# A change to a kernel

A Trainium2 kernel in Tile. Each change is traced through the code before it is run; then its result is given, and at the end why.

## The inputs

From the reference program:

~~~python
kernel_name = 'mk_macaron_d1_jaxref_r4_e3b5d6'
~~~

The reference program's inputs, by name, type and shape:

~~~text
L0_attn_x: float32 [2, 1024, 512]
L0_attn_Wq: float32 [512, 512]
L0_attn_Wk: float32 [512, 512]
L0_attn_Wv: float32 [512, 256]
L0_attn_Wgk1: float32 [512, 16]
L0_attn_Wgk2: float32 [16, 512]
L0_attn_bgk2: float32 [512]
L0_attn_Wg: float32 [512, 256]
L0_attn_Wnorm: float32 [64]
L0_attn_Wo: float32 [256, 512]
L0_ffn_gate_w: float32 [64, 512]
L0_ffn_mask_up_w: float32 [8, 512, 8]
L0_ffn_gate_proj_w: float32 [8, 352, 512]
L0_ffn_up_proj_w: float32 [8, 352, 512]
L0_ffn_down_proj_w: float32 [8, 512, 352]
L0_ffn_inv_map: int32 [8, 8]
~~~

## The kernel

This version passes the check below. Parts that the changes do not touch are left out, as marked.

~~~python
from contextlib import ExitStack, nullcontext
from itertools import chain, islice, repeat
import concourse.bass as bass
import concourse.tile as tile
from concourse import mybir
from concourse._compat import with_exitstack
from concourse.masks import make_identity
F32 = mybir.dt.float32
F32R = mybir.dt.float32r
I32 = mybir.dt.int32
U32 = mybir.dt.uint32
AF = mybir.ActivationFunctionType
ALU = mybir.AluOpType
AX = mybir.AxisListType
PSUM = bass.MemoryType.PSUM
DRAM = bass.MemoryType.DRAM
P = 128
B, L, D = 2, 1024, 512
NT = B * L
NJ = NT // P
KD = D // P
EPS = 1e-5
H, DK, DV, LOW = 4, 128, 64, 16
CH = 64
TA = 256
NBLK = TA // P
NTA = L // TA
GATE_NORM = 16.0
NE, NG, GS, DI = 64, 8, 8, 352
GC = (DI + P - 1) // P
NC = NG * GC
TF = 512
NTT = TF // P
ENDS = (0, NG - 1)
CAP = 1472
TILES = [min(TF, CAP - i) for i in range(0, CAP, TF)]
NYD = len(TILES) * TF
LROW = 32
RING = 5
UNITS = 3
ITEM = UNITS * D
NSTG = 3
NAT = 14
NEG = -3.0e38
TINY = 2.0 ** -126
ORDER = [0, 2, 1, 3]
@with_exitstack
def macaron_kernel(
    ctx: ExitStack,
    tc: tile.TileContext,
    x: bass.AP,
    w_ffn: bass.AP,
    w_att: bass.AP,
    wgk1: bass.AP,
    wgk2: bass.AP,
    bgk2: bass.AP,
    wnorm: bass.AP,
    gate_wT: bass.AP,
    mask_upT: bass.AP,
    mask_up4: bass.AP,
    inv_map: bass.AP,
    out: bass.AP,
):
    nc = tc.nc
    glob = ctx.enter_context(tc.tile_pool(name="glob", bufs=1))
    ring = ctx.enter_context(tc.tile_pool(name="ring", bufs=RING))
    stgp = ctx.enter_context(tc.tile_pool(name="stg", bufs=NSTG))
    xnp = ctx.enter_context(tc.tile_pool(name="xnp", bufs=4))
    sml = ctx.enter_context(tc.tile_pool(name="sml", bufs=2))
    dram = ctx.enter_context(tc.tile_pool(name="dram", bufs=1, space=DRAM))
    psm = ctx.enter_context(tc.tile_pool(name="psm", bufs=3, space=PSUM))
    psp = ctx.enter_context(tc.tile_pool(name="psp", bufs=1, space=PSUM))
    def ctile(shape, name, dtype=F32):
        return glob.tile(shape, dtype, tag=name, name=name)
    def dtile(shape, name):
        return dram.tile(shape, F32, tag=name, name=name)
    def pm():
        return psm.tile([P, D], F32, tag="m", name="pm")
    def pp():
        return psp.tile([P, D], F32, tag="p", name="pp")
    def py(i, shape, name):
        return psp.tile(shape, F32, tag=f"y{i}", name=name)
    xr = x.rearrange("b (n p) d -> (b n) p d", p=P)
    outr = out.rearrange("b (n p) d -> (b n) p d", p=P)
    X = [ctile([P, D], f"X{j}") for j in range(NJ)]
    for j in range(NTT):
        (nc.scalar if j % 2 else nc.sync).dma_start(X[j], xr[j])
    nc.scalar.preload_act_table_set("exp_and_others")
    xn_d = [dtile([P, 2, KD, TF], f"xn_d{t}") for t in range(NT // TF)]
    sm_d = [[dtile([P, TF], f"sm_d{h}_{t}") for t in range(NT // TF)] for h in range(2)]
    lrow_d = [dtile([TF, NG, LROW], f"lrow_d{t}") for t in range(NT // TF)]
    xnr_d = dtile([NT, D], "xnr_d")
    list_d = [
        {g: dtile([NT, LROW], f"list_d{n}_{g}") for g in range(NG) if g not in ENDS}
        for n in range(2)
    ]
    listed_by = {g: [] for g in range(NG)}
    SYNC = mybir.DependencyInfo(mybir.DependencyClass.Sync, mybir.DependencyReason.DATA)
    y_d = [dtile([NYD, D], f"y_d{i}") for i in range(2)]
    mt_d = {c: dtile([P, 2 * P], f"mt_d{c}") for c in range(NC) if c // GC in ENDS}
    ident = ctile([P, P], "ident")
    make_identity(nc, ident)
# ... lines 103 to 107 left out
    before = ctile([P, P], "before")
# ... lines 109 to 116 left out
    most = ctile([1, 1], "most", I32)
    lrow = ctile([P, NTT, NG, LROW], "lrow", F32R)
    mgw = [ctile([P, D], f"mgw{h}", F32R) for h in range(2)]
    mhalf = ctile([P, NBLK * H], "mhalf")
    nc.gpsimd.memset(mhalf, -0.5)
    class Feeder:
        def __init__(self):
# ... lines 124 to 132 left out
            for u, (kind, n, c, _) in enumerate(self.units):
                key = (kind, n, c)
                if key not in self.first:
                    self.first[key] = u
                    self.order.append(key)
                self.last[key] = u
            self.slots = {}
# ... lines 140 to 143 left out
        def load(self):
            u = self.loaded
            if u >= len(self.units) or u - self.split >= NSTG:
                return
            kind, n, c, i = self.units[u]
            src = w_ffn if kind == "f" else w_att
            t = stgp.tile([P, D], F32, tag="stg", name="stg")
            nc.sync.dma_start(t, src[c][:, i * D : (i + 1) * D])
            self.stg[u] = t
            self.loaded += 1
        def step(self):
            u = self.split
            if u >= len(self.units):
                return False
            kind, n, c, i = self.units[u]
            key = (kind, n, c)
            if self.order.index(key) >= self.retired + RING:
                return False
            while self.loaded <= u:
                self.load()
            if u == self.first[key]:
                self.slots[key] = ring.tile([P, 2 * ITEM], F32R, tag="w", name="w")
# ... lines 166 to 169 left out
            hi = t[:, i * D : (i + 1) * D]
            nc.scalar.copy(hi, s)
            sub = nc.gpsimd if u < UNITS or (u < 15 and i == 2) else nc.vector
            queue = pow_first if sub is nc.gpsimd else norm_first
            with tc.issue_after(queue[0].ins) if u < 15 else nullcontext():
                sub.tensor_tensor(t[:, ITEM + i * D : ITEM + (i + 1) * D], s, hi, ALU.subtract)
            self.split += 1
            return True
        def tick(self, n):
            for _ in range(n):
                if not self.step():
                    break
            for _ in range(NSTG):
                self.load()
        def get(self, kind, n, c):
            key = (kind, n, c)
            while self.split <= self.last[key]:
                assert self.step(), key
            return self.slots[key]
        def retire(self):
            self.retired += 1
# ... lines 191 to 201 left out
    ORDER_ONLY = mybir.DependencyInfo(mybir.DependencyClass.NoSync, mybir.DependencyReason.DATA)
    def in_order(i):
        if tables["last"] is not None:
            tc.add_manual_dep(i.ins, tables["last"].ins.name, ORDER_ONLY, reason="table order")
        tables["last"] = i
    def act(out, in_, func, **kw):
        if tables["on"]:
            need = "sigmoid_and_others" if func == AF.Sigmoid else "natural_log_exp_and_others"
            if tables["set"] != need:
                in_order(nc.scalar.preload_act_table_set(need))
                tables["set"] = need
        i = nc.scalar.activation(out, in_, func, **kw)
        if tables["on"]:
            in_order(i)
        else:
            tables["last"] = i
    def attention_setup():
        for half in range(2):
            nc.gpsimd.dma_start(wn[half * 64 : half * 64 + 64], wnorm.unsqueeze(1))
        gk1 = stgp.tile([P, D], F32, tag="stg", name="gk1")[:, 0 : KD * LOW]
        gk1 = gk1.rearrange("p (k n) -> p k n", n=LOW)
        nc.gpsimd.dma_start(gk1, wgk1.rearrange("(k p) n -> p k n", p=P))
        nc.gpsimd.memset(gk1s.bitcast(F32), 0.0)
        for q in range(3):
            nc.gpsimd.tensor_copy(gk1s[:, :, q * 32 : q * 32 + LOW], gk1)
        nc.gpsimd.tensor_tensor(gk1s[:, :, 96 : 96 + LOW], gk1, gk1s[:, :, 0:LOW], ALU.subtract)
        gk2 = stgp.tile([P, D], F32, tag="stg", name="gk2")
        nc.gpsimd.memset(gk2, 0.0)
        for q in range(4):
            nc.gpsimd.dma_start(gk2[q * 32 : q * 32 + LOW], wgk2)
        for q in (0, 2):
            nc.gpsimd.dma_start(gk2[q * 32 + LOW : q * 32 + LOW + 1], bgk2.unsqueeze(0))
        nc.gpsimd.tensor_copy(gk2s, gk2)
        nc.gpsimd.tensor_tensor(gk2s[64:96], gk2[64:96], gk2s[64:96], ALU.subtract)
    def mm3(dst, lh, ll, rh, rl, start, stop):
        nc.tensor.matmul(dst, lh, rh, start=start, stop=False)
        nc.tensor.matmul(dst, lh, rl, start=False, stop=False)
        nc.tensor.matmul(dst, ll, rh, start=False, stop=stop)
    def layernorm_stats(js, after=None):
        n = len(js)
        st = sml.tile([P, n, 6], F32, tag="ln_st", name="ln_st")
        mv = sml.tile([P, n, 2], F32, tag="ln_mv", name="ln_mv")
        for i, j in enumerate(js):
            st_i = nc.vector.bn_stats(st[:, i], X[j])
            if after is not None:
                tc.add_manual_dep(st_i.ins, after.ins.name, ORDER_ONLY, reason="norm order")
            nc.vector.bn_aggr(mv[:, i], st[:, i])
        ve = sml.tile([P, n], F32, tag="ln_ve", name="ln_ve")
        nc.vector.tensor_scalar(ve, mv[:, :, 1], EPS, None, ALU.add)
        rstd = sml.tile([P, n], F32, tag="ln_rstd", name="ln_rstd")
        pow_end[0] = nc.gpsimd.tensor_tensor(rstd, ve, mhalf[:, :n], ALU.pow)
        return mv, rstd
    def normed_T(j, i, mv, rstd, xh, xl, ps, r, keep=False):
        xn = rt.tile([P, D], F32, tag="b2", name="xn", bufs=2)
# ... lines 256 to 261 left out
        for k in range(KD):
            nc.tensor.transpose(pt[:, k], xn[:, k * P : (k + 1) * P], ident)
        s = slice(i * P, (i + 1) * P)
        nc.scalar.copy(xh[:, :, s], pt)
        nc.vector.tensor_tensor(xl[:, :, s], pt, xh[:, :, s], ALU.subtract)
    rt = ctx.enter_context(tc.tile_pool(name="rt", bufs=1))
    def router_setup(setup, gw, idx_i):
        def stile(shape, name, dtype=F32):
            return setup.tile(shape, dtype, tag=name, name=name)
# ... lines 271 to 289 left out
        nc.vector.tensor_scalar(rmask[:, 9:10], q[:, 0:1], 2.0, None, ALU.is_equal)
        for g in (0, 3):
            for a in range(2):
                nc.vector.tensor_scalar(
                    rmask[:, a * 4 + g : a * 4 + g + 1], q[:, 1:2], float(g), rmask[:, 8 + a : 9 + a],
                    ALU.is_equal, ALU.mult,
                )
        nc.vector.tensor_tensor(fold, ident[:, 0:NE], ident[:, NE : 2 * NE], ALU.add)
        idx = stile([NE, NE], "idx")
        nc.vector.tensor_copy(idx, idx_i)
        neg = stile([NE, NE], "neg")
        nc.vector.tensor_scalar(neg, idx, 0.0, float(NE), ALU.is_lt, ALU.mult)
        nc.vector.tensor_tensor(idx, idx, neg, ALU.add)
        nc.vector.tensor_scalar(idx, idx, 0.0, float(NE - 1), ALU.max, ALU.min)
        nc.vector.tensor_scalar(perm, idx, row[0:NE], None, ALU.is_equal)
    def list_setup():
        nc.gpsimd.memset(before, 1.0)
        nc.gpsimd.affine_select(
            out=before, in_=before, compare_op=ALU.is_ge, fill=0.0, base=-1,
            pattern=[[1, P]], channel_multiplier=-1,
        )
        nc.gpsimd.memset(allones, 1.0)
        nc.gpsimd.memset(count, 0.0)
        nc.gpsimd.memset(lrow.bitcast(F32), 0.0)
        ti = rt.tile([P, 2, NJ], I32, tag="ti", name="ti")
        nc.gpsimd.iota(ti[:, 0], pattern=[[P, NJ]], base=0, channel_multiplier=1)
        nc.gpsimd.iota(ti[:, 1], pattern=[[-P, NJ]], base=NT - 1, channel_multiplier=-1)
        nc.gpsimd.tensor_copy(token, ti[:, 0])
        nc.gpsimd.tensor_copy(from_end, ti[:, 1])
    def rows_setup():
        for h in range(2):
            raw = stgp.tile([P, D], F32, tag="stg", name="raw")
            nc.gpsimd.dma_start(raw, mask_up4[h])
            nc.gpsimd.tensor_copy(mgw[h], raw)
            nc.gpsimd.tensor_tensor(raw, raw, mgw[h], ALU.subtract)
            nc.gpsimd.tensor_scalar(raw, raw, rmask[:, 9:10], None, ALU.mult)
            nc.gpsimd.tensor_scalar(mgw[h], mgw[h], rmask[:, 8:9], None, ALU.mult)
            nc.gpsimd.tensor_tensor(mgw[h], mgw[h], raw, ALU.add)
        zero = stgp.tile([P, D], F32, tag="stg", name="zero")
        nc.gpsimd.memset(zero, 0.0)
        for y in y_d:
            nc.gpsimd.dma_start(y[CAP:NYD], zero[0 : NYD - CAP])
    prep_end = [None]
    def prep(t, res, alloc, each=False):
        js = range(t * NTT, (t + 1) * NTT)
        xh = xnp.tile([P, KD, TF], F32R, tag="xn", name="xh")
        xl = xnp.tile([P, KD, TF], F32R, tag="xn", name="xl")
        res["xn"] = (xh, xl)
        stats = None if each else layernorm_stats(js, prep_end[0])
        yield
        for i, j in enumerate(js):
            mv, rstd = layernorm_stats([j]) if each else stats
            normed_T(j, i, mv, rstd, xh, xl, pm() if each else alloc(), 0 if each else i, True)
            yield
        nc.sync.dma_start(xn_d[t][:, 0], xh.bitcast(F32))
        nc.sync.dma_start(xn_d[t][:, 1], xl.bitcast(F32))
        pl = alloc()
        for n, xx in enumerate((xh, xl)):
            for k in range(KD):
                nc.tensor.matmul(
                    pl, gws[:, k].rearrange("p a e -> p (a e)"), xx[:, k],
                    start=(n == 0 and k == 0), stop=(n == 1 and k == KD - 1),
                )
        lgT = rt.tile([P, TF], F32, tag="b2", name="lgT", bufs=2)
        nc.scalar.copy(lgT, pl)
        yield
        pl = alloc()[:, 0 : NTT * NE].rearrange("p (i e) -> p i e", e=NE)
        for i in range(NTT):
            nc.tensor.matmul(pl[:, i], lgT[:, i * P : (i + 1) * P], fold, start=True, stop=True)
        lg = rt.tile([P, NTT, NE], F32, tag="lg", name="lg")
        nc.vector.tensor_copy(lg, pl)
        yield
        mx = sml.tile([P, NTT, 8], F32, tag="mx", name="mx")
        rest = rt.tile([P, NTT, NE], F32, tag="rest", name="rest")
        for i in range(NTT):
            nc.vector.max(mx[:, i], lg[:, i])
            nc.vector.match_replace(rest[:, i], mx[:, i], lg[:, i], NEG)
        ex = rt.tile([P, NTT, NE], F32, tag="ex", name="ex")
        nc.vector.tensor_tensor(ex, lg, mx[:, :, 0:1].to_broadcast([P, NTT, NE]), ALU.subtract)
        act(ex, ex, AF.Exp)
        yield
        ssum = sml.tile([P, NTT], F32, tag="ssum", name="ssum")
        nc.vector.tensor_reduce(ssum, ex, AX.X, ALU.add)
        rsum = sml.tile([P, NTT], F32, tag="rsum", name="rsum")
# ... lines 374 to 382 left out
        wT = rt.tile([NE, TF], F32, tag="b2", name="wT", bufs=2)
        nc.scalar.copy(wT, pw)
        yield
        pf = alloc()[:, 0 : NTT * NE].rearrange("p (i e) -> p i e", e=NE)
        for i in range(NTT):
            nc.tensor.matmul(pf[:, i], wT[:, i * P : (i + 1) * P], perm, start=True, stop=True)
        fl = rt.tile([P, NTT * NG, GS], F32, tag="lg", name="fl")
        nc.vector.tensor_copy(fl, pf.rearrange("p i (g s) -> p (i g) s", s=GS))
        es = rt.tile([P, NTT * NG, GS], F32, tag="rest", name="es")
        act(es, fl, AF.Exp)
        sc = sml.tile([P, NTT * NG], F32, tag="sc", name="sc")
# ... lines 394 to 399 left out
        gs = sml.tile([P, NTT * NG], F32, tag="gs", name="gs")
        nc.vector.tensor_reduce(gs, es, AX.X, ALU.add)
        em = sml.tile([P, NTT * NG], F32, tag="em", name="em")
# ... lines 403 to 414 left out
        for h in range(2):
# ... lines 416 to 422 left out
            if h == 0:
                sm = res["sm"] = rt.tile([P, TF], F32R, tag="sm", name="sm", bufs=2)
            else:
                sm = rt.tile([P, TF], F32, tag="b2", name="sm", bufs=2)
            nc.scalar.copy(sm, ph)
            nc.sync.dma_start(sm_d[h][t], sm.bitcast(F32))
            yield
    def place(n, t, alloc):
        o = ORDER.index(t) * NTT
        blk = slice(t * NTT, (t + 1) * NTT)
        sel = sml.tile([P, NTT, NG], F32, tag="sel", name="sel")
        nc.vector.tensor_scalar(sel, sh[:, blk], 0.0, None, ALU.is_gt)
# ... lines 435 to 447 left out
        un = sml.tile([P, NTT, NG], F32, tag="un", name="un")
# ... lines 449 to 454 left out
        nc.vector.tensor_copy(place_i[:, blk], place_f[:, blk])
        nc.vector.tensor_scalar(un, place_f[:, blk], float(CAP), None, ALU.min)
        nc.vector.tensor_copy(yrow_i[:, blk], un)
        if t == ORDER[-1]:
            mf = sml.tile([1, 1], F32, tag="mf", name="mf")
# ... lines 460 to 466 left out
    def indirect(**kw):
        i = nc.gpsimd.indirect_dma_start(**kw)
        if indirects[0] is not None:
            tc.add_manual_dep(i.ins, indirects[0].ins.name, ORDER_ONLY, reason="order")
        indirects[0] = i
        return i
    def to_list(n, g, j, rows):
        i = indirect(
            out=list_d[n][g][:, :],
            out_offset=bass.IndirectOffsetOnAxis(ap=place_i[:, j, g : g + 1], axis=0),
            in_=rows, in_offset=None,
        )
        for o in listed_by[g]:
            tc.declare_no_dep(i.ins, o.ins, reason="other rows of the list")
        listed_by[g].append(i)
    def ffn(n, res0, filler, last):
        first = n == 0
        with ExitStack() as es:
            kr = es.enter_context(tc.tile_pool(name=f"kr{n}", bufs=2, reuse_waits="tile"))
            kf = es.enter_context(tc.tile_pool(name=f"kf{n}", bufs=2, reuse_waits="tile"))
            fill = []
            def slot():
                for it, k in fill:
                    for _ in range(k):
                        next(it, None)
            def drain():
                for it, _ in fill:
                    for _ in it:
                        pass
            pend = []
            steps = [0]
            for g in listed_by:
                listed_by[g] = []
            def chunk(w, nt, xh, xl, mt=None, sm=None):
                wk = w.rearrange("p (h u) -> p h u", h=2)
                si = steps[0]
                steps[0] += 1
                s = slice(0, nt)
                for half in range(2):
                    ps = py(2 * si + half, [P, D], "pgu") if first and si < 2 else pm()
                    ps = ps[:, s]
                    for k in range(KD):
                        o = k * 256 + half * P
                        mm3(
                            ps, wk[:, 0, o : o + P], wk[:, 1, o : o + P], xh[:, k, s], xl[:, k, s],
                            k == 0, mt is None and k == KD - 1,
                        )
                    if mt is not None:
                        nc.tensor.matmul(
                            ps, mt[:, half * P : half * P + P], sm, start=False, stop=True
                        )
                    if half == 0:
                        a = kf.tile([P, TF], F32, tag="a", name="a")
                        act(a[:, s], ps, AF.Sigmoid)
                        nc.vector.tensor_tensor(a[:, s], a[:, s], ps, ALU.mult)
                    else:
                        nc.vector.tensor_tensor(a[:, s], a[:, s], ps, ALU.mult)
                        ah = kr.tile([P, TF], F32R, tag="ah", name="ah")
                        nc.scalar.copy(ah[:, s], a[:, s])
                        al = kr.tile([P, TF], F32R, tag="al", name="al")
                        nc.vector.tensor_tensor(al[:, s], a[:, s], ah[:, s], ALU.subtract)
                    slot()
                return ah, al
            def down():
                if not pend:
                    return
                c, w, nt, ah, al, d, retire, end = pend.pop()
                i = c % GC
                if i == 0:
                    d["y"] = [py(b, [P, D], "y") for b in range(NTT)]
                for b in range(NTT):
                    s = slice(b * P, min(nt, (b + 1) * P))
                    mm3(
                        d["y"][b][0 : s.stop - s.start], ah[:, s], al[:, s], w[:, 2 * D : 3 * D],
                        w[:, ITEM + 2 * D : ITEM + 3 * D], i == 0, i == GC - 1,
                    )
                if retire:
                    feeder.retire()
                if i == GC - 1:
                    end(d["y"])
            def run(c, nt, d, mt, retire, end):
                w = feeder.get("f", n, c)
                ah, al = chunk(w, nt, d["xn"][0], d["xn"][1], mt, d.get("sm"))
                down()
                pend.append((c, w, nt, ah, al, d, retire, end))
                slot()
                if c % GC == GC - 1:
                    drain()
                feeder.tick(UNITS)
            def load_mu(kd, h):
                t = [
                    kd.tile([P, D], F32, tag="xr", name=f"mu_{a}", bufs=3 if h == 0 else 2).bitcast(F32R)
                    for a in "hl"
                ]
                src = mu[:, :, h * 32 : h * 32 + 32].rearrange("p k (g s) -> p k g s", s=GS)
                hi, lo = (v.rearrange("p (k g q s) -> p k g q s", g=4, q=4, s=GS) for v in t)
                for q in range(4):
                    nc.vector.tensor_copy(hi[:, :, :, q], src)
                    nc.vector.tensor_tensor(lo[:, :, :, q], src, hi[:, :, :, q], ALU.subtract)
                return t
            def make_mt(c, mus, w):
                g = (c // GC) % 4
                pt = (pm() if c < GC else pp())[:, 0 : 2 * P]
                for i, (a, half) in enumerate(((0, 0), (0, 1), (1, 0))):
                    for k in range(KD):
                        nc.tensor.matmul(
                            pt, mus[a][:, k * P : (k + 1) * P],
                            w[:, half * ITEM + k * 256 : half * ITEM + k * 256 + 256],
                            start=(i == 0 and k == 0), stop=(i == 2 and k == KD - 1),
                        )
                mt = kr.tile([P, 2 * P], F32R, tag="mt", name="mt", bufs=GC)
                nc.scalar.copy(mt, pt)
                lo = kf.tile([P, D], F32, tag="row", name="mtl", bufs=4)[:, 0 : 2 * P]
                nc.vector.tensor_tensor(lo, pt, mt, ALU.subtract)
                nc.vector.tensor_scalar(lo, lo, rmask[:, 4 + g : 5 + g], None, ALU.mult)
                nc.vector.scalar_tensor_tensor(mt, mt, rmask[:, g : g + 1], lo, ALU.mult, ALU.add)
                nc.sync.dma_start(mt_d[c], mt.bitcast(F32))
                return mt
            def load_mt(c):
                mt = kr.tile([P, 2 * P], F32R, tag="mt", name="mt", bufs=GC)
                nc.sync.dma_start(mt.bitcast(F32), mt_d[c])
                return mt
            def load_tile(t, h):
                xh = xnp.tile([P, KD, TF], F32R, tag="xn", name="xh")
                xl = xnp.tile([P, KD, TF], F32R, tag="xn", name="xl")
                nc.sync.dma_start(xh.bitcast(F32), xn_d[t][:, 0])
                nc.sync.dma_start(xl.bitcast(F32), xn_d[t][:, 1])
                sm = rt.tile([P, TF], F32R, tag="sm", name="sm", bufs=2)
                nc.sync.dma_start(sm.bitcast(F32), sm_d[h][t])
                return {"xn": (xh, xl), "sm": sm}
            def add_dense(g, t):
                def end(y):
                    for b in range(NTT):
                        j = t * NTT + b
                        nc.vector.scalar_tensor_tensor(
                            X[j], y[b], sh[:, j, g : g + 1], X[j], ALU.mult, ALU.add
                        )
                        if g == ENDS[-1]:
                            last(j)
                return end
            def load_list(g, t):
                d = {}
                for i in range(NTT):
                    j = t * NTT + i
                    if i == 0:
                        lr = kr.tile([P, NTT, LROW], F32, tag="lr", name="lr")
                        nc.sync.dma_start(
                            lr, lrow_d[t].rearrange("(i p) g c -> g p i c", p=P)[g]
                        )
                    to_list(n, g, j, lr[:, i])
                    yield
            def lists(g):
                return chain.from_iterable(load_list(g, t) for t in ORDER)
            def paced(steps, at):
                for i in range(at[-1] + 1):
                    for _ in range(at.count(i)):
                        next(steps, None)
                    yield
            def bring(g, j, d, ks):
                h, q = divmod(g, 4)
                nt = TILES[j]
                lt = ks.tile([P, NTT, LROW], F32R, tag="lt", name="lt")
                ld = nc.sync.dma_start(
                    lt.bitcast(F32),
                    list_d[n][g][j * TF : (j + 1) * TF].rearrange("(b p) c -> p b c", p=P),
                )
                for i in listed_by[g]:
                    tc.add_manual_dep(ld.ins, i.ins.name, SYNC, reason="list")
                ids = sml.tile([P, NTT], I32, tag="ids", name="ids")
                nc.gpsimd.tensor_copy(ids, lt.bitcast(F32)[:, :, 3 * GS])
                part = slice(q * LROW, q * LROW + LROW)
                xr = {}
                def gather(b):
                    xr[b] = ks.tile([P, D], F32, tag="xr", name="xr", bufs=3)
                    indirect(
                        out=xr[b][:, :], out_offset=None, in_=xnr_d[:, :],
                        in_offset=bass.IndirectOffsetOnAxis(ap=ids[:, b : b + 1], axis=0),
                    )
                def masked(b):
                    ps = pm()
                    nc.tensor.matmul(
                        ps, lm[part, b * P : (b + 1) * P], mgw[h][part], start=True, stop=True
                    )
                    nc.vector.tensor_tensor(xr[b], xr[b], ps, ALU.add)
                def turn(b):
                    s = slice(b * P, min(nt, (b + 1) * P))
                    m = s.stop - s.start
                    pt = pp().rearrange("p (k s) -> p k s", k=KD)
                    for k in range(KD):
                        nc.tensor.transpose(
                            pt[:, k, 0:m], xr[b][0:m, k * P : (k + 1) * P], ident[0:m, 0:m]
                        )
                    nc.scalar.copy(xh[:, :, s], pt[:, :, 0:m])
                    nc.vector.tensor_tensor(xl[:, :, s], pt[:, :, 0:m], xh[:, :, s], ALU.subtract)
                yield
                gather(0)
                gather(1)
                pl = pp()
                for b in range(NTT):
                    nc.tensor.matmul(
                        pl[0:LROW, b * P : (b + 1) * P], lt[:, b], identr, start=True, stop=True
                    )
                lm = ks.tile([P, TF], F32R, tag="lm", name="lm", bufs=1)
                nc.scalar.copy(lm[part], pl[0:LROW])
                xh = xnp.tile([P, KD, TF], F32R, tag="xn", name="xh")
                xl = xnp.tile([P, KD, TF], F32R, tag="xn", name="xl")
                d["xn"] = (xh, xl)
                yield
                yield
                masked(0)
                gather(2)
                yield
                for b in range(NTT):
                    if b + 1 < NTT:
                        masked(b + 1)
                    turn(b)
                    if b + 3 < NTT:
                        gather(b + 3)
                    yield
            def store_y(g, j):
                def end(y):
                    for b in range(NTT):
                        r = j * TF + b * P
                        m = min(P, TILES[j] - b * P)
                        yb = kf.tile([P, D], F32, tag="yb", name="yb", bufs=NTT)
                        nc.scalar.copy(yb[0:m], y[b][0:m])
                        nc.sync.dma_start(y_d[g % 2][r : r + m], yb[0:m])
                return end
            def add_list(g):
                todo = []
                for t in ORDER:
                    for i in range(NTT):
                        j = t * NTT + i
                        yg = kf.tile([P, D], F32, tag="row", name="yg", bufs=4)
                        indirect(
                            out=yg[:, :], out_offset=None, in_=y_d[g % 2][:, :],
                            in_offset=bass.IndirectOffsetOnAxis(ap=yrow_i[:, j, g : g + 1], axis=0),
                        )
                        todo.append((j, yg))
                        if len(todo) > 3:
                            add(g, *todo.pop(0))
                        yield
                while todo:
                    add(g, *todo.pop(0))
                    yield
            def add(g, j, yg):
                nc.vector.scalar_tensor_tensor(
                    X[j], yg, sh[:, j, g : g + 1], X[j], ALU.mult, ALU.add
                )
            def overflow():
                TO = 2 * P
                with tc.If(nc.values_load(most[0:1, 0:1], min_val=0, max_val=NT) > CAP), \
                        tc.tile_pool(name=f"ov{n}", bufs=1) as ov:
                    so = ov.tile([P, NJ, NG], F32, name="so")
                    nc.vector.scalar_tensor_tensor(so, place_f, float(CAP), sh, ALU.is_ge, ALU.mult)
                    w = [kf.tile([P, D], F32, tag="row", name="w", bufs=4) for _ in range(UNITS)]
                    mc = kf.tile([P, D], F32, tag="row", name="mc", bufs=4)
                    mc = mc.rearrange("p (k c) -> p k c", k=KD)
                    mt = ov.tile([P, 2 * P], F32, name="mt")
                    rows = ov.tile([P, 1], F32, name="rows")
                    xs, xl = (
                        [
                            kf.tile([P, D], F32, tag="yb", name="xo", bufs=NTT)
                            .rearrange("p (k s) -> p k s", s=TO)
                            for _ in range(2)
# ... lines 732 to 734 left out
                    sm = rt.tile([P, TF], F32, tag="b2", name="sm", bufs=2)[:, 0:TO]
                    a = kf.tile([P, TF], F32, tag="a", name="a")[:, 0:TO]
                    for c in range(GC, NC - GC):
                        g = c // GC
                        h, q = divmod(g, 4)
                        if c % GC == 0:
                            nc.vector.tensor_scalar(
                                rows, rgroup, float(q), rmask[:, 8:9], ALU.is_equal, ALU.mult
# ... lines 743 to 758 left out
                        for i in range(NT // TO):
                            t, o = divmod(i * TO, TF)
                            nc.sync.dma_start(sm, sm_d[h][t][:, o : o + TO])
                            for k in range(2):
                                xk = slice(2 * k, 2 * k + 2)
                                nc.sync.dma_start(xs[k], xn_d[t][:, 0, xk, o : o + TO])
                                nc.sync.dma_start(xl[k], xn_d[t][:, 1, xk, o : o + TO])
# ... lines 766 to 780 left out
                            for b in range(TO // P):
# ... lines 782 to 789 left out
                                )
            sparse = [(g, j) for g in range(1, NG - 1) for j in range(len(TILES))]
            data = dict(res0)
            ks_stack = ExitStack()
            ks = ks_stack.enter_context(tc.tile_pool(name=f"ks{n}", bufs=2, reuse_waits="tile"))
            if first:
                with tc.issue_after(norm_first[0].ins):
                    mus = load_mu(ks, 0)
            mts = {}
            listed = paced(lists(2), [0, 2, 4, 6, 9, 11, 13, 15, 18, 19, 20, 21, 22, 23, 24, 25])
            for i, t in enumerate(ORDER):
                d, data = data, {}
                del fill[:]
                if i == 0:
                    fill.append((place(n, t, pp), 2))
                if i + 1 < len(ORDER):
                    fill.append((chain(prep(ORDER[i + 1], data, pp), place(n, ORDER[i + 1], pp)), 2))
                else:
                    fill.append((bring(1, 0, data, ks), 1))
                if i:
                    fill.append((islice(listed, 3 * GC), 1))
                for c in range(GC):
                    if first and i == 0:
                        mts[c] = make_mt(c, mus, feeder.get("f", n, c))
                        for j in range(ORDER[c + 1] * NTT, (ORDER[c + 1] + 1) * NTT):
                            nc.sync.dma_start(X[j], xr[j])
                    elif i == 0:
                        mts[c] = load_mt(c)
                    if first and i == 1 and c == 0:
                        with tc.issue_after(pow_end[0].ins):
                            rows_setup()
                    run(c, TF, d, mts[c], i == len(ORDER) - 1, add_dense(0, t))
            def last_mt(c):
                cc = (NG - 1) * GC + c
                mts[c] = make_mt(cc, mus, feeder.get("f", n, cc)) if first else load_mt(cc)
            LISTED = [0, 1, 2, 3, 6, 9, 12, 15, 18, 20, 21, 22, 23, 24, 25, 26]
            for i, (g, j) in enumerate(sparse):
                d, data = data, {}
                del fill[:]
                if i + 1 < len(sparse):
                    fill.append((bring(*sparse[i + 1], data, ks), 1))
                if j == 0:
                    added = chain(repeat(None, 4), add_list(g - 1) if g > 1 else iter(()))
                    listed = iter(())
                    if g + 2 < NG - 1:
                        listed = paced(lists(g + 2), LISTED)
                fill.append((islice(added, 3 * GC if j < len(TILES) - 1 else None), 1))
                fill.append((islice(listed, 3 * GC), 1))
                if first and (g, j) == (1, 1):
                    with tc.issue_after(pow_end[0].ins):
                        attention_setup()
                if i == len(sparse) - 1:
                    data = load_tile(ORDER[0], 1)
                    ks_stack.close()
                    if first:
                        kd = es.enter_context(tc.tile_pool(name="kd", bufs=1, reuse_waits="tile"))
                        mus = load_mu(kd, 1)
                for c in range(GC):
                    if i == len(sparse) - 1 and c:
                        last_mt(c - 1)
                    run(g * GC + c, TILES[j], d, None, j == len(TILES) - 1, store_y(g, j))
            overflow()
            g = NG - 1
            last_mt(GC - 1)
            added = paced(
                add_list(g - 1), [4, 4, 5, 5, 6, 6, 7, 8, 9, 10, 11, 12, 13, 14, 15, 16, 17, 18, 19]
            )
            for i, t in enumerate(ORDER):
                d, data = data, {}
                del fill[:]
                fill.append((islice(added, 3 * GC), 1))
                if i + 1 < len(ORDER):
                    data = load_tile(ORDER[i + 1], 1)
                else:
                    fill.append((filler, 1))
                for c in range(GC):
                    run(g * GC + c, TF, d, mts[c], i == len(ORDER) - 1, add_dense(g, t))
            down()
    groups = [(b, g) for g in range(NTA) for b in range(B)]
    def blocks(n):
        b, g = groups[n]
        return [(b * L + g * TA) // P + i for i in range(NBLK)]
    atiles = {}
    def front(n):
        js = blocks(n)
        mv, rstd = layernorm_stats(js)
        xt = xnp.tile([P, 2, KD, TA], F32R, tag="xn", name="xt")
        d = atiles[n] = {"xt": xt}
        yield
# ... lines 879 to 888 left out
        lr = sml.tile([P, TA], F32R, tag="lr", name="lr")
# ... lines 890 to 893 left out
    def attention(filler):
        with ExitStack() as es:
            aw = es.enter_context(tc.tile_pool(name="aw", bufs=1, reuse_waits="tile"))
            ka = es.enter_context(tc.tile_pool(name="ka", bufs=2, reuse_waits="tile"))
            cmask = aw.tile([P, P], F32, tag="cmask", name="cmask")
            nc.gpsimd.memset(cmask, 1.0)
            nc.gpsimd.affine_select(
                out=cmask, in_=cmask, compare_op=ALU.is_ge, fill=0.0, base=0,
                pattern=[[1, P]], channel_multiplier=-1,
            )
            reset = aw.tile([P, TA // CH, CH], F32, tag="reset", name="reset")
# ... lines 905 to 907 left out
            at_sb = [aw.tile([P, NBLK, P], F32, tag=f"at{i}", name=f"at{i}") for i in range(2)]
            off_sb = [aw.tile([P, NBLK, 2], F32, tag=f"off{i}", name=f"off{i}") for i in range(2)]
# ... lines 910 to 912 left out
            def unit(u):
                w = feeder.get("a", 0, u // UNITS)
                o = (u % UNITS) * D
                return w[:, o : o + D], w[:, ITEM + o : ITEM + o + D]
            state = {}
            hd = {}
            nn = len(groups)
            nm = nn * H
            def kt_(name, tag, bufs, shape=(P, TA)):
                return ka.tile(list(shape), F32, tag=tag, name=name, bufs=bufs)
            def zgates(m):
# ... lines 924 to 931 left out
                nc.scalar.activation(ta, pz, AF.Abs)
                nc.vector.tensor_scalar(kd, pz, 0.0, None, ALU.min)
                act(ta, ta, AF.Exp, scale=-1.0)
                act(ta, ta, AF.Ln, bias=1.0)
# ... lines 936 to 949 left out
            def qk(m, a):
# ... lines 951 to 953 left out
                for k in range(KD):
                    wh, wl = unit(a * KD + k)
                    s = slice(h * DK, (h + 1) * DK)
                    mm3(ps, wh[:, s], wl[:, s], xt[:, 0, k], xt[:, 1, k], k == 0, k == KD - 1)
                d = hd[m]
                if a == 0:
                    nc.vector.scalar_tensor_tensor(d["qe"], ps, DK ** -0.5, d["qe"], ALU.mult, ALU.mult)
                else:
                    nc.vector.tensor_tensor(d["kd"], d["kd"], ps, ALU.mult)
            def vg(n, i):
# ... lines 964 to 969 left out
                ps = pm()
                s = slice(i * P, (i + 1) * P)
                for k in range(KD):
                    wh, wl = unit(2 * KD + k)
                    mm3(ps, xt[:, 0, k, s], xt[:, 1, k, s], wh, wl, k == 0, k == KD - 1)
                nc.scalar.copy(d["vg"][:, i].rearrange("p a d -> p (a d)"), ps)
            def gate(n):
                d = atiles[n]
                sg = kt_("sg", "sg", 1, (P, NBLK, H * DV))
                act(sg, d["sg"], AF.Sigmoid)
                nc.vector.tensor_tensor(d["sg"], d["sg"], sg, ALU.mult)
            def scores(m):
# ... lines 982 to 985 left out
                kt = kt_("kt", "kt", 2, (P, NBLK, P))
                nc.scalar.copy(kt, pt)
                d["kt"] = kt
                pa = py(2, [P, NBLK, P], "pa")
                for i in range(NBLK):
                    s = slice(i * P, (i + 1) * P)
                    nc.tensor.matmul(pa[:, i], d["kd"][:, s], d["qe"][:, s], start=True, stop=True)
                at = at_sb[m % 2]
# ... lines 994 to 997 left out
            def states(m):
# ... lines 999 to 1008 left out
                for i in range(NBLK):
                    so = state.get((b, h))
                    sn = kt_("st", f"st{b}{h}", 2, (P, DV))
                    if so is None:
                        nc.vector.tensor_copy(sn, ps[:, i])
                    else:
                        nc.vector.tensor_scalar(
                            sp[:, i], so[0], so[1], d["ee"][:, i, 0:1], ALU.mult, ALU.mult
# ... lines 1017 to 1038 left out
            def norm(n):
                t = atiles[n]
                po = t["o"].rearrange("p i d -> p (i d)")
                sq = rt.tile([P, D], F32, tag="b2", name="sq", bufs=2)
                nc.scalar.activation(sq, po, AF.Square)
                ms = sml.tile([P, NBLK * H], F32, tag="ms", name="ms")
                nc.vector.tensor_reduce(ms, sq.rearrange("p (a d) -> p a d", d=DV), AX.X, ALU.add)
                nc.vector.tensor_scalar(ms, ms, 1.0 / DV, EPS, ALU.mult, ALU.add)
                r = sml.tile([P, NBLK * H], F32, tag="rs", name="rs")
# ... lines 1048 to 1056 left out
            def outT(n):
                t = atiles[n]
                pt = py(2, [P, D], "pot") if n == nn - 1 else pm()
                pt = pt.rearrange("p (i a s) -> p i a s", i=NBLK, a=2)
                for i in range(NBLK):
                    for a in range(2):
                        nc.tensor.transpose(pt[:, i, a], t["sg"][:, i, a * P : (a + 1) * P], ident)
                oh = ka.tile([P, NBLK, 2, P], F32R, tag="oh", name="oh", bufs=1)
                ol = ka.tile([P, NBLK, 2, P], F32R, tag="ol", name="ol", bufs=1)
                nc.scalar.copy(oh, pt)
                nc.vector.tensor_tensor(ol, pt, oh, ALU.subtract)
                t["oh"], t["ol"] = oh, ol
            def proj(n, i):
                t = atiles[n]
                ps = pm() if n < nn - 1 else (pp(), py(3, [P, D], "pproj"))[i]
                for a in range(2):
                    wh, wl = unit(12 + a)
                    mm3(ps, t["oh"][:, i, a], t["ol"][:, i, a], wh, wl, a == 0, a == 1)
                j = blocks(n)[i]
                nc.vector.tensor_tensor(X[j], X[j], ps, ALU.add)
# ... lines 1077 to 1079 left out
            def adv(n, k):
                if n < nn:
                    if n not in fr:
                        fr[n] = front(n)
                    for _ in range(k):
                        next(fr[n], None)
# ... lines 1086 to 1142 left out
    with tc.tile_pool(name="setup", bufs=1, reuse_waits="tile") as setup:
        gw = setup.tile([P, KD, NE], F32, tag="gw", name="gw")
        nc.scalar.dma_start(gw, gate_wT.rearrange("(k p) e -> p k e", p=P))
        nc.scalar.dma_start(mu, mask_upT.rearrange("(k p) e -> p k e", p=P))
        idx_i = setup.tile([NE, NE], I32, tag="idx_i", name="idx_i")
        nc.scalar.dma_start(idx_i, inv_map.rearrange("g s -> (g s)").partition_broadcast(NE))
        pre = prep(ORDER[0], res, pp, True)
        for _ in range(1 + NTT):
# ... lines 1151 to 1155 left out
        for _ in pre:
# ... lines 1157 to 1161 left out
def kernel(**inputs):
# ... lines 1163 to 1166 left out
    def chunks_T(w):
        return w.reshape(NC, P, KD, P).transpose(0, 3, 2, 1)
    def rows(w):
        return w.reshape(-1, P, w.shape[1]).transpose(1, 0, 2)
    def columns(w):
        return np.concatenate([w, np.zeros((NG, GC * P - DI, D), w.dtype)], axis=1)
    gu = np.stack(
        [chunks_T(columns(a[f"L0_ffn_{m}_proj_w"])) for m in ("gate", "up")], axis=3
# ... lines 1175 to 1183 left out
    layout = {
# ... lines 1185 to 1193 left out
        "mask_up4": np.tile(
# ... lines 1195 to 1200 left out
    for name, v in layout.items():
        v = np.ascontiguousarray(v)
        arrays[f"in_{name}"] = v
        args.append(
            nc.dram_tensor(f"in_{name}", v.shape, mybir.dt.from_np(v.dtype), kind="ExternalInput").ap()
        )
    out = nc.dram_tensor("out_x", (B, L, D), F32, kind="ExternalOutput").ap()
    with tile.TileContext(nc) as tc:
        macaron_kernel(tc, *args, out)
    r = run_bass_kernel_spmd(nc, [arrays], core_ids=[0])
    return r.results[0]["out_x"]
~~~

## The check

Each version is built for the chip and then run in the instruction-level simulator with its race detector on. The run must end, and the outputs must be finite and agree with the reference within bounds. A version can fail by a data race, a semaphore race, a deadlock, NaN or inf, wrong values, a read of memory that it has not written, or a refusal by the build. The simulator fills memory that was never written with NaN and refuses most reads of bytes that still belong to an earlier tile. Tile gives a tile its slot at its first write; tiles of one tag take their slots in the order in which the code first writes them, while other ready work may be reordered; a deadlock over slots is found when the kernel is built.

## Change 1, to the kernel above

~~~diff
--- before.py
+++ after.py
@@ -32,7 +32,7 @@
 TF = 512
 NTT = TF // P
 ENDS = (0, NG - 1)
-CAP = 1472
+CAP = 640
 TILES = [min(TF, CAP - i) for i in range(0, CAP, TF)]
 NYD = len(TILES) * TF
 LROW = 32
@@ -328,7 +328,9 @@
         zero = stgp.tile([P, D], F32, tag="stg", name="zero")
         nc.gpsimd.memset(zero, 0.0)
         for y in y_d:
-            nc.gpsimd.dma_start(y[CAP:NYD], zero[0 : NYD - CAP])
+            for r in range(CAP, NYD, P):
+                m = min(P, NYD - r)
+                nc.gpsimd.dma_start(y[r : r + m], zero[0:m])
     prep_end = [None]
     def prep(t, res, alloc, each=False):
         js = range(t * NTT, (t + 1) * NTT)
@@ -527,6 +529,8 @@
                         nc.vector.tensor_tensor(al[:, s], a[:, s], ah[:, s], ALU.subtract)
                     slot()
                 return ah, al
+            def blocks_of(nt):
+                return [(b, slice(b * P, min(nt, b * P + P))) for b in range(-(-nt // P))]
             def down():
                 if not pend:
                     return
@@ -534,8 +538,7 @@
                 i = c % GC
                 if i == 0:
                     d["y"] = [py(b, [P, D], "y") for b in range(NTT)]
-                for b in range(NTT):
-                    s = slice(b * P, min(nt, (b + 1) * P))
+                for b, s in blocks_of(nt):
                     mm3(
                         d["y"][b][0 : s.stop - s.start], ah[:, s], al[:, s], w[:, 2 * D : 3 * D],
                         w[:, ITEM + 2 * D : ITEM + 3 * D], i == 0, i == GC - 1,
@@ -649,7 +652,7 @@
                     )
                     nc.vector.tensor_tensor(xr[b], xr[b], ps, ALU.add)
                 def turn(b):
-                    s = slice(b * P, min(nt, (b + 1) * P))
+                    s = blocks_of(nt)[b][1]
                     m = s.stop - s.start
                     pt = pp().rearrange("p (k s) -> p k s", k=KD)
                     for k in range(KD):
@@ -662,12 +665,13 @@
                 gather(0)
                 gather(1)
                 pl = pp()
-                for b in range(NTT):
+                for b, _ in blocks_of(nt):
                     nc.tensor.matmul(
                         pl[0:LROW, b * P : (b + 1) * P], lt[:, b], identr, start=True, stop=True
                     )
                 lm = ks.tile([P, TF], F32R, tag="lm", name="lm", bufs=1)
-                nc.scalar.copy(lm[part], pl[0:LROW])
+                nl = len(blocks_of(nt)) * P
+                nc.scalar.copy(lm[part, 0:nl], pl[0:LROW, 0:nl])
                 xh = xnp.tile([P, KD, TF], F32R, tag="xn", name="xh")
                 xl = xnp.tile([P, KD, TF], F32R, tag="xn", name="xl")
                 d["xn"] = (xh, xl)
@@ -676,18 +680,19 @@
                 masked(0)
                 gather(2)
                 yield
-                for b in range(NTT):
-                    if b + 1 < NTT:
+                nb = len(blocks_of(nt))
+                for b in range(nb):
+                    if b + 1 < nb:
                         masked(b + 1)
                     turn(b)
-                    if b + 3 < NTT:
+                    if b + 3 < nb:
                         gather(b + 3)
                     yield
             def store_y(g, j):
                 def end(y):
-                    for b in range(NTT):
+                    for b, s in blocks_of(TILES[j]):
                         r = j * TF + b * P
-                        m = min(P, TILES[j] - b * P)
+                        m = s.stop - s.start
                         yb = kf.tile([P, D], F32, tag="yb", name="yb", bufs=NTT)
                         nc.scalar.copy(yb[0:m], y[b][0:m])
                         nc.sync.dma_start(y_d[g % 2][r : r + m], yb[0:m])
~~~

### Trace

1. The hunks in order.
- `CAP = 640`: by the lines kept, `TILES = [512, 128]` (was 512, 512, 448) and `NYD = 1024` (was 1536). This touches `y_d`, `yrow_i`, the `sparse` list and the condition in `overflow`.
- `rows_setup`: the tail of each `y_d` is zeroed by a loop over 128-row pieces.
- `blocks_of(nt)`: new Python helper giving (block, slice) pairs.
- `down`: loops over `blocks_of(nt)`; touches PSUM tags `y0` to `y3`.
- `turn`: its slice comes from `blocks_of`.
- `pl` and `lm` in `bring`: only the blocks that exist are transposed and copied.
- `masked`/`turn`/`gather` loop: bounded by `nb`.
- `store_y`: loops over the blocks that exist.

2. `blocks_of(512)`: `-(-512 // 128)` is 4, with slices 0:128, 128:256, 256:384, 384:512. `blocks_of(128)`: one entry, (0, 0:128). For the old 448 the last slice would be 384:448, the old value. No empty slices arise with 640. The helper is defined in `ffn` before its users run.

3. Zero rows: `range(640, 1024, 128)` gives r = 640, 768, 896, with m = 128 each. The source is `zero[0:128]`, which `memset` wrote. `yrow_i` is limited by `ALU.min` to `float(CAP)` = 640, a zeroed row. Rows 0:512 are stored by `store_y(g, 0)` and 512:640 by `store_y(g, 1)`. Every row that `add_list` can index is written. This closes.

4. `down` with nt = 128: `d["y"]` names four tiles, but only `d["y"][0]` is written, by three chunks of `mm3` starting with `i == 0` and stopping with `i == GC - 1`. `store_y(g, 1)` reads block 0 only. The other three tiles have neither write nor read, so by first-write allocation they take no slot. No unwritten PSUM is read.

5. `bring` with nt = 128: `pl` columns 0:128 are written, `nl` = 128, and `lm[part, 0:128]` is copied. `masked(0)` reads `lm[part, 0:128]`. In the loop nb = 1, so there is no `masked(1)`, and `turn(0)` writes `xh[:, :, 0:128]`. `chunk` reads `xh[:, k, 0:128]`. The widths agree. `gather(1)` and `gather(2)` are still issued without condition; their tiles are never read, but their indices `ids[:, 1:2]` and `ids[:, 2:3]` are used. Those come from list rows 640:768 and 768:896. Are those rows written? This leads to the lists.

6. How many steps does each group now give its fillers? `run` calls `slot()` twice in `chunk` and once after `down`, so 3 per chunk and 9 per tile with GC = 3. The drain at the last chunk only exhausts the iterators in `fill`, and the list work is entered as `islice(listed, 3 * GC)`, a hard limit of 9 per tile. With three tiles a group gave 27 steps. `LISTED` ends at 26, so `paced` has 27 steps: an exact match with the old count. With two tiles a group gives 18.

7. By hand for g = 1. At j = 0, `g + 2 < NG - 1` is 3 < 7, so `listed = paced(lists(3), LISTED)`. Tile j = 0 advances steps 0 to 8: entries 0, 1, 2, 3, 6, five calls. Tile j = 1 advances steps 9 to 17: entries 9, 12, 15, three calls. Entries 18, 20, 21, 22, 23, 24, 25, 26 are not reached. Does anything resume the iterator? At g = 2, j = 0 the code executes `listed = iter(())` and then `listed = paced(lists(4), LISTED)`. The old generator is dropped. For g = 3, eight of sixteen `to_list` calls are never emitted.

8. Is there unlimited draining, as for `added`? That entry has `3 * GC if j < len(TILES) - 1 else None`, so the last tile drains `add_list`; the `listed` entry has no such branch. The earlier `lists(2)` pacing runs over i = 1, 2, 3 of the dense loop, 27 steps against a last entry of 25, so group 2 is complete. The writer of group 1's list is not in the printed lines; parts of `place` are left out and are not guessed at.

9. Which rows of `list_d[0][3]` stay unwritten? `lists` walks `ORDER = [0, 2, 1, 3]`, so the eight emitted calls cover tiles 0 and 2: at most 8 * 128 = 1024 rows of the 2048. Each call scatters one block at `place_i`. The names `token` and `from_end` suggest that chosen tokens fill from the front and the others from the back, but the exact formula is left out of `place`. With k chosen among those 1024 tokens, that layout leaves rows k to 1023 + k unwritten. Then `bring(3, 1)` loads `list_d[n][g][512:1024]`, which includes unwritten rows unless all 1024 were chosen. If k is below 512, `bring(3, 0)` already meets them.

10. Do the dependencies catch this? `for i in listed_by[g]` adds edges only to the calls that were emitted; a missing call gives no edge and no wait. So there is neither a hang nor a race here, only a read of rows that no instruction writes. `list_d` is a DRAM tile with no initial fill in the printed lines, so those bytes are the simulator's NaN fill. The load into `lt` reads them; if that passed, `nc.gpsimd.tensor_copy(ids, lt.bitcast(F32)[:, :, 3 * GS])` would turn them into I32, and `gather(1)` would use them as row indices into `xnr_d` of 2048 rows. An index made from NaN has no valid row. The new `nb` limits do not help, since the copy into `ids` covers all four blocks and `gather(1)`, `gather(2)` are unconditional.

11. `added` in the sparse loop: four empty steps, then 20 for `add_list`; the first tile takes 9 and the last is drained. `store_y(g - 1, 1)` runs in `down` of the next group's first chunk, after two slots, before the first gather at step 4. In the last group `added` has steps up to 19, and four dense tiles give 36. Both close.

12. `overflow` now sees a lower limit: any of groups 1 to 6 with more than 640 tokens takes the `If`. It runs after all sparse tiles, and much of its body is left out, so no finding is drawn. It would in any case be met after `bring(3, ...)`.

13. Weighing: block bounds, zeroed rows and PSUM use hold. The list pacing does not: half the calls for groups 3 to 6 are dropped, for n = 0 first. The first consequence expected is a load of never-written `list_d` rows feeding gather indices, reported as an unwritten read or an out-of-bounds index. A report of NaN is the nearest alternative, and wrong values a further one because missing tokens also lose their contribution.

Verdict before the run: it reads memory that it has not written, or goes out of bounds (chance of passing: 4 in 100).

### Result

The version produced NaN or inf.

~~~text
NonfiniteError: list_d0_3_118 has 10112 nan elements, 61.71875%
~~~

## Trying a fix

Steps 7 to 9 found this: `list_d0_3_118` is `list_d[0][3]`. The 10112 NaN elements at 61.71875% imply a 16384-element read, 512 rows of `LROW`, with 316 rows unwritten. Draining `listed` in the last tile, like `added`, supplies them for any length of `TILES`.

~~~diff
--- before.py
+++ after.py
@@ -840,5 +840,5 @@
                         listed = paced(lists(g + 2), LISTED)
                 fill.append((islice(added, 3 * GC if j < len(TILES) - 1 else None), 1))
-                fill.append((islice(listed, 3 * GC), 1))
+                fill.append((islice(listed, 3 * GC if j < len(TILES) - 1 else None), 1))
                 if first and (g, j) == (1, 1):
                     with tc.issue_after(pow_end[0].ins):
~~~

The last tile's `drain()` now emits the remaining eight `to_list` calls before group g + 2 is brought, so every row is scattered and `listed_by` orders the load behind all sixteen. Pool counts stay the same. The main risk is hidden behind this fault: with `CAP = 640` the `overflow` branch is likely taken, and much of its body is not printed. The burst of scatters follows program order and adds little risk. Chance of passing: 77 in 100.

The patched version passed the check.

The run confirms that the full set of `to_list` calls removes the NaN. The patched version was not run on a chip. It does not show whether `overflow` was entered; that forecast rested on left-out lines. The patch cures the fault and keeps the change, but gives up even pacing: half of a group's scatters are issued together. A `LISTED` whose last entry is at most 17 would be another place to mend.

## Why change 1 failed

A generator step that is never taken emits no instruction, and an edge made from `listed_by` can wait only for calls that exist. Both come from the code. Before the change, three tiles gave exactly the 27 steps that `LISTED` needs, so the capped `islice` lost nothing. A chip would be harmed too: the scatters are absent from the program, so stale rows would serve as tokens and row indices.

The trace in hindsight. Steps 6 to 8 decided it, and their counts hold: 9 per tile, 18 per group, eight of sixteen calls.

Step 13 ranks "reported as an unwritten read or an out-of-bounds index" first and NaN as the alternative; the check reported NaN in the list. Step 10's account of the gather was not tested, since the message names the list and not a gather.

Step 11 is false in "then 20 for `add_list`": sixteen gather steps plus three remaining adds make 19, which matches the 19 entries paced for the last group.

Step 9 rested on names and on left-out lines of `place`. Under its layout, 196 written rows fit either k = 196 in the load of `bring(3, 0)` or k = 708 in that of `bring(3, 1)`; the message does not tell which. Step 12 left `overflow` open; the patched version passes with it unchanged.

To carry over. When a constant that sets the number of tiles shrinks, recount the steps given to every paced generator against its last entry, and look for an unlimited drain before the generator is replaced.
